# A change to a kernel

A Trainium2 kernel in raw Bass. Each change is traced through the code before it is run; then its result is given, and at the end why.

## The inputs

From the reference program:

~~~python
kernel_name = 'mk_gnn_preln_d4_gnn_r32_c6fd5d'
~~~

The reference program's inputs, by name, type and shape:

~~~text
x: float32 [3125, 64]
src: int32 [103125]
dst: int32 [103125]
edge_attr_64: float32 [103125, 64]
edge_attr_64_n2: float32 [103125, 64]
edge_type_8: int32 [103125]
edge_weight: float32 [103125]
L0_gnn_W_self: float32 [2, 64, 64]
L0_gnn_W_neigh: float32 [2, 64, 64]
L0_gnn_b_neigh: float32 [2, 64]
L1_gnn_a_mu0: float32 [64]
L1_gnn_a_ls0: float32 [64]
L1_gnn_a_mu1: float32 [64]
L1_gnn_a_ls1: float32 [64]
L1_gnn_W0: float32 [64, 64]
L1_gnn_b0: float32 [64]
L1_gnn_W1: float32 [64, 64]
L1_gnn_b1: float32 [64]
L2_gnn_W1l: float32 [64, 320]
L2_gnn_b1l: float32 [320]
L2_gnn_W1r: float32 [64, 320]
L2_gnn_b1r: float32 [320]
L2_gnn_att1: float32 [5, 64]
L2_gnn_bias1: float32 [64]
L2_gnn_W2l: float32 [64, 320]
L2_gnn_b2l: float32 [320]
L2_gnn_W2r: float32 [64, 320]
L2_gnn_b2r: float32 [320]
L2_gnn_att2: float32 [5, 64]
L2_gnn_bias2: float32 [64]
L2_gnn_Wfc: float32 [64, 64]
L2_gnn_bfc: float32 [64]
L3_gnn_W1: float32 [8, 64, 64]
L3_gnn_Q1: float32 [8, 64, 4]
L3_gnn_K1: float32 [8, 64, 4]
L3_gnn_b1: float32 [64]
L3_gnn_W2: float32 [8, 64, 64]
L3_gnn_Q2: float32 [8, 64, 4]
L3_gnn_K2: float32 [8, 64, 4]
L3_gnn_b2: float32 [64]
~~~

## The kernel

This version passes the check below. Parts that the changes do not touch are left out, as marked.

~~~python
import concourse.bass as bass
from concourse import mybir
from concourse.alu_op_type import AluOpType as ALU
from contextlib import ExitStack
F32 = mybir.dt.float32
BF16 = mybir.dt.bfloat16
I32 = mybir.dt.int32
ACT = mybir.ActivationFunctionType
AX = mybir.AxisListType.X
P = 128
N = 3125
E = 103125
D = 64
BN = 125
# ... lines 15 to 17 left out
NT = 7
NS = NT * P
EP = 125
HALF = 8
U = 2 * HALF
# ... lines 23 to 25 left out
BANK = 512
R = 8
HA = 5
HR = 4
# ... lines 30 to 33 left out
FAR = -1e30
SRC, SRC_TYPE, BLOCK, DLOC, WEIGHT, SRC_LO, SRC_HI, TYPE = range(8)
assert NCH * C >= E + NB * C and NCH % U == 0 and NS >= NCH
def build(nc, io, out):
    ctx = ExitStack()
    with ctx:
        phase = [0]
        def sb(name, shape, dt=F32, stack=ctx):
            return stack.enter_context(nc.sbuf_tensor(f"{name}_{phase[0]}", shape, dt))
# ... lines 43 to 60 left out
        pos = sb("pos", [P, P])
# ... lines 62 to 104 left out
        with st:
# ... lines 106 to 123 left out
            be = sb("be", [P, 2, NT], F32, st)
# ... lines 125 to 147 left out
            with nc.Block() as block:
# ... lines 149 to 215 left out
                def _(pe):
# ... lines 217 to 220 left out
                    for k in range(2):
                        last = nc.tensor.transpose(ps_row[0:NT, k * P:(k + 1) * P], be[:, k, :], ident[:, :])
                    last.then_inc(s_rowsT, 1)
                    pe.wait_ge(s_slotA, 1)
                    for a in range(NREC):
                        if a >= 2:
                            pe.wait_ge(s_slotC, a - 1)
                        for t in range(NT):
                            last = nc.tensor.transpose(ps_turn[:, a % 2, t * P:(t + 1) * P], fin[:, a, t, :], ident[:, :])
                        last.then_inc(s_slotT, 1)
                @block.scalar
                def _(act):
                    act.wait_ge(s_rowsT, 1)
                    nc.scalar.activation(rows7[:, :, :], ps_row[0:NT, 0:2 * P].rearrange("t (k c) -> t k c", k=2),
                                         ACT.Copy).then_inc(s_rowsC, 1)
                    for a in range(NREC):
# ... lines 237 to 240 left out
                        nc.scalar.activation(dest, ps_turn[:, a % 2, 0:NS].rearrange("p (g e) -> p g e", e=HALF), ACT.Copy).then_inc(s_slotC, 1)
                    act.wait_ge(s_x, 16 * 39)
                    for k in (1, 3):
                        last = nc.scalar.activation(e_ls[:, k, :], e_ls[:, k, :], ACT.Exp)
                    last.then_inc(s_slotC, 1)
# ... lines 246 to 329 left out
        def norm(act, dve, part_of, st_tiles):
# ... lines 331 to 339 left out
            link(v.tensor_tensor(cen[:, :, :], X[:, :, :], mean[:, :].unsqueeze(2).to_broadcast([BN, NB, D]), ALU.subtract))
# ... lines 341 to 345 left out
            link(v.tensor_tensor(cen[:, :, :], cen[:, :, :], var[:, :].unsqueeze(2).to_broadcast([BN, NB, D]), ALU.mult))
# ... lines 347 to 361 left out
        class Counted:
            def __init__(self, name, credit=0):
                self.sem, self.base, self.credit = sem(name), 0, credit
            def at(self, n):
                return self.base + self.credit + n
            def over(self, n):
                self.base += self.credit + n
        staged = [Counted(f"staged_{h}") for h in range(2)]
        gathered = [Counted(f"gathered_{j}") for j in range(U)]
# ... lines 371 to 379 stand in the diff
        z_made = Counted("z_made", 2)
        self_kept = Counted("self_scores_kept", 2)
        leaky_made = Counted("leaky_made")
        pool_seen = sem("pool_saw_stage")
        sp_seen = sem("sp_saw_stash")
        pe_seen = sem("pe_saw_stage")
# ... lines 386 to 393 left out
        def stage_half(sp, stage, i, h, others=()):
            sp.wait_ge(chunk_done.sem, chunk_done.at((i - 1) * U + HALF * (h + 1)))
# ... lines 396 to 401 left out
        def gather_loop(pool, stage, G, width, table, field):
            with pool.Fori(0, TURNS) as i:
                for h in range(2):
                    pool.wait_ge(staged[h].sem, staged[h].at(16 * i + 16))
                    pool.sem_inc(pool_seen, 1)
                    for j in range(HALF * h, HALF * (h + 1)):
                        pool.indirect_dma_start(G[:, j, 0:width], None, table,
                                                bass.IndirectOffsetOnAxis(stage[:, h, field, j % HALF:j % HALF + 1], 0)
# ... lines 410 to 416 stand in the diff
                nc.tensor.matmul(ps[:, k * BANK:(k + 1) * BANK], zero[:, 0:P], zero[:, :], start=True, stop=True)
        def sum_chunk(ps_sum, S, j, M, width, block):
            return nc.tensor.matmul(ps_sum[0:BN, bass.ds(block * P, width)], S[:, j, :], M,
                                    start=False, stop=True, skip_group_check=True)
        def sums(ps_sum, width):
            return ps_sum[0:BN, 0:NB * P].rearrange("p (b f) -> p b f", f=P)[:, :, 0:width]
        def once(name):
            return sem(f"{name}_{phase[0]}")
        dense_ready = Counted("dense_ready")
        turned_b = Counted("blocks_turned")
        copied_b = Counted("blocks_copied")
        multiplied_b = Counted("blocks_multiplied")
        taken_b = Counted("blocks_taken")
        def dense(cat, k, pieces, take, before=None, after=None, sp_program=None, between=None, act_between=None):
            phase[0] += 1
            es = ExitStack()
            with es:
# ... lines 434 to 436 left out
                with nc.Block() as block:
# ... lines 438 to 451 left out
                    def _(pe):
# ... lines 453 to 458 left out
                        for b in range(NB):
# ... lines 460 to 464 left out
                            for n, w in enumerate(pieces):
                                last = nc.tensor.matmul(ps_o[0:BN, b % 2, n, 0:w.shape[1]], catT[0:k, b % 2, 0:BN], w,
                                                        start=True, stop=True)
                            last.then_inc(multiplied_b.sem, 1)
                    @block.scalar
                    def _(act):
                        for b in range(NB):
# ... lines 472 to 474 left out
                            nc.scalar.activation(catT[0:k, b % 2, 0:BN], ps_t[0:k, b % 2, 0:BN], ACT.Copy).then_inc(copied_b.sem, 1)
# ... lines 476 to 496 left out
        def weighted_sums(SUM, hist):
            phase[0] += 1
            es = ExitStack()
            with es:
                stage = sb("stage", [P, 2, R, HALF], I32, es)
                stage_f = stage[:, :, :, :].bitcast(F32)
                G = sb("gathered_rows", [P, U, D], F32, es)
                M = sb("messages", [P, U, D + 1], F32, es)
                S = sb("onehots", [P, U, BN], F32, es)
# ... lines 506 to 509 left out
                ps_sum = pb("ps_sum", [P, 7 * BANK], F32, es)
# ... lines 511 to 513 left out
                with nc.Block() as block:
# ... lines 515 to 528 left out
                    def _(pool):
                        gather_loop(pool, stage, G, D, node_table, SRC)
                    @block.scalar
                    def _(act):
                        with act.Fori(0, TURNS) as i:
                            for h in range(2):
                                act.wait_ge(staged[h].sem, staged[h].at(16 * i + 16))
                                for j in range(HALF * h, HALF * (h + 1)):
                                    act.wait_ge(gathered[j].sem, gathered[j].at(16 * i + 16))
                                    nc.scalar.activation(M[:, j, 0:D], G[:, j, :], ACT.Copy,
                                                         scale=stage_f[:, h, WEIGHT, j % HALF:j % HALF + 1]).then_inc(msg_made.sem, 1)
                    @block.vector
                    def _(dve):
                        v = nc.vector
                        v.memset(zero[:, :], 0.0)
                        v.memset(M[:, :, D:D + 1], 1.0).then_inc(ready, 1)
                        with dve.Fori(0, TURNS) as i:
                            for h in range(2):
                                dve.wait_ge(staged[h].sem, staged[h].at(16 * i + 16))
                                if hist:
                                    for tile, field, w in ((Lo, SRC_LO, P), (Hi, SRC_HI, NB)):
                                        v.tensor_tensor(tile[:, HALF * h:HALF * (h + 1), :],
                                                        pos[:, 0:w].unsqueeze(1).to_broadcast([P, HALF, w]),
                                                        stage_f[:, h, field, :].unsqueeze(2).to_broadcast([P, HALF, w]), ALU.is_equal)
                                make_onehots(S, i, h).then_inc(onehot_made.sem, 1)
                        dve.wait_ge(finished, 1)
                        if hist:
                            v.tensor_copy(HIST[:, :], ps_hist[:, 0:NB]).then_inc(hist_made, 1)
                        link(v.tensor_copy(SUM[:, :, :], sums(ps_sum, D + 1)))
                        if hist:
# ... lines 559 to 565 stand in the diff
                        with pe.Fori(0, TURNS) as i:
                            for j in range(U):
                                h = j // HALF
                                if j % HALF == 0:
                                    pe.wait_ge(staged[h].sem, staged[h].at(16 * i + 16))
                                    pe.sem_inc(pe_seen, 1)
# ... lines 572 to 578 left out
                                pe.wait_ge(msg_made.sem, msg_made.at(i * U + j + 1))
                                sum_chunk(ps_sum, S, j, M[:, j, :], D + 1, at[j % 4]).then_inc(chunk_done.sem, 1)
# ... lines 581 to 584 left out
                msg_made.over(NCH)
                onehot_made.over(2 * TURNS)
                chunk_done.over(NCH)
        def attribute_sums(SUM, attr):
            phase[0] += 1
            es = ExitStack()
            with es:
                stage = sb("stage", [P, 2, R, HALF], I32, es)
                stage_f = stage[:, :, :, :].bitcast(F32)
                G = sb("gathered_rows", [P, U, 2 * D], F32, es)
                A = sb("attributes", [P, U, D], F32, es)
                S = sb("onehots", [P, U, BN], F32, es)
                zero = sb("zero_bank", [P, BANK], F32, es)
                ps_sum = pb("ps_sum", [P, 7 * BANK], F32, es)
                ready, finished = (once(x) for x in ("set_up", "loop_over"))
                with nc.Block() as block:
                    @block.sync
                    def _(sp):
                        with sp.Fori(0, TURNS) as i:
                            for h in range(2):
                                stage_half(sp, stage, i, h)
                                for q in range(0, HALF, 4):
                                    first = nc.values_load_multi_w_load_instructions(
                                        rows[0:1, 1, bass.ds(i * U + HALF * h + q, 4)], engines=[mybir.EngineType.SP],
# ... lines 609 to 613 left out
                    def _(pool):
                        gather_loop(pool, stage, G, D, node_table, SRC)
                    @block.vector
                    def _(dve):
                        v = nc.vector
                        v.memset(zero[:, :], 0.0).then_inc(ready, 1)
                        with dve.Fori(0, TURNS) as i:
                            for h in range(2):
                                dve.wait_ge(staged[h].sem, staged[h].at(16 * i + 16))
                                make_onehots(S, i, h).then_inc(onehot_made.sem, 1)
                                for j in range(HALF * h, HALF * (h + 1)):
                                    dve.wait_ge(gathered[j].sem, gathered[j].at(16 * i + 16))
                                    dve.wait_ge(attr_loaded[j].sem, attr_loaded[j].at(16 * i + 16))
                                    v.tensor_tensor(G[:, j, D:2 * D], G[:, j, 0:D], A[:, j, :], ALU.mult).then_inc(msg_made.sem, 1)
                        dve.wait_ge(finished, 1)
# ... lines 629 to 635 stand in the diff
                            for j in range(U):
                                h = j // HALF
                                if j % HALF == 0:
                                    pe.wait_ge(staged[h].sem, staged[h].at(16 * i + 16))
                                    pe.sem_inc(pe_seen, 1)
                                if j % 4 == 0:
# ... lines 642 to 644 left out
                                pe.wait_ge(msg_made.sem, msg_made.at(i * U + j + 1))
                                sum_chunk(ps_sum, S, j, G[:, j, :], 2 * D, at[j % 4]).then_inc(chunk_done.sem, 1)
                        nc.tensor.matmul(ps_sum[:, 6 * BANK + 3 * P:7 * BANK], zero[:, 0:P], zero[:, 0:P], start=False, stop=True,
# ... lines 648 to 650 left out
                msg_made.over(NCH)
                onehot_made.over(2 * TURNS)
                chunk_done.over(NCH)
# ... lines 654 to 745 left out
        PEN_L, PEN_R, CONT, LAST = range(4)
        ROW_L, ROW_R, ROW_C, LINK_L, LINK_R, LINK_C = range(6)
        def segments_phase():
            phase[0] += 1
            es = ExitStack()
            with es:
# ... lines 752 to 760 left out
                ends_made, ends_turned, links_made, links_turned, masks_made, masks_stored, products = (once(x) for x in (
                    "ends_made", "ends_turned", "links_made", "links_turned", "masks_made", "masks_stored", "weight_products"))
                with nc.Block() as block:
                    @block.vector
                    def _(dve):
                        v = nc.vector
                        link(v.tensor_copy(ends[:, 0, :, :], key[:, :, 0].unsqueeze(2).to_broadcast([P, NT, HA])))
                        v.tensor_copy(ends[:, 1, :, :], key[:, :, C - 1].unsqueeze(2).to_broadcast([P, NT, HA])).then_inc(ends_made, 1)
# ... lines 769 to 795 left out
                    def _(pe):
                        pe.wait_ge(ends_made, 1)
                        for k in range(2):
                            for t in range(NT):
                                last = nc.tensor.transpose(ps_r[0:HA, k, t * P:(t + 1) * P], ends[:, k, t, :], ident[:, :])
                        last.then_inc(ends_turned, 1)
                        for l in range(2):
                            for k in range(2):
                                for r in range(R):
                                    n = ((l * 2 + k) * R + r) * HR
                                    last = nc.tensor.matmul(ps_w[0:D, n:n + HR], w3t[:, l, r, :], kq[:, l, r, k, :], start=True, stop=True)
                        last.then_inc(products, 1)
                        pe.wait_ge(links_made, 1)
                        for t in range(NT):
                            last = nc.tensor.transpose(ps_c[:, t * HA:(t + 1) * HA], link_n[:, t * P:(t + 1) * P], ident[0:HA, 0:HA])
# ... lines 811 to 829 left out
        def softmax_phase(SCORE, heads, leaky, with_self):
            phase[0] += 1
            es = ExitStack()
            with es:
# ... lines 834 to 848 left out
                with nc.Block() as block:
# ... lines 850 to 855 left out
                    def _(pe):
                        for n in range(len(fields)):
                            if n >= 2:
                                pe.wait_ge(sm_copied_in.sem, sm_copied_in.at(n - 1))
                            for t in range(NT):
                                last = nc.tensor.transpose(ps_t[:, n % 2, t * P:(t + 1) * P], SCORE[:, t * P:(t + 1) * P, n], ident[:, :])
                            last.then_inc(sm_turned_in.sem, 1)
                        for n, (tile, at) in enumerate(rounds):
                            pe.wait_ge(sm_ends_made.sem, sm_ends_made.at(n + 1))
                            for t in range(NT):
                                last = nc.tensor.transpose(ps_r[0:heads, t * P:(t + 1) * P], by_chunk(tile)[:, :, t, at], ident[:, :])
                            last.then_inc(sm_ends_turned.sem, 1)
                            pe.wait_ge(sm_carry_made.sem, sm_carry_made.at(n + 1))
                            for t in range(NT):
                                last = nc.tensor.transpose(ps_c[:, t * heads:(t + 1) * heads], carry[:, t * P:(t + 1) * P],
# ... lines 871 to 873 left out
                        for n, (tile, h) in enumerate(fields):
                            if n >= 2:
                                pe.wait_ge(sm_copied_out.sem, sm_copied_out.at(n - 1))
                            for t in range(NT):
                                last = nc.tensor.transpose(ps_t[:, n % 2, t * P:(t + 1) * P], tile[:, h, t * P:(t + 1) * P], ident[:, :])
                            last.then_inc(sm_turned_out.sem, 1)
                    @block.scalar
                    def _(act):
                        for n, (tile, h) in enumerate(fields):
                            act.wait_ge(sm_turned_in.sem, sm_turned_in.at(n + 1))
                            nc.scalar.activation(tile[:, h, :], ps_t[:, n % 2, 0:NS], ACT.Copy).then_inc(sm_copied_in.sem, 1)
# ... lines 885 to 887 left out
                        for n in range(len(fields)):
                            act.wait_ge(sm_turned_out.sem, sm_turned_out.at(n + 1))
                            nc.scalar.activation(SCORE[:, :, n], ps_t[:, n % 2, 0:NS], ACT.Copy).then_inc(sm_copied_out.sem, 1)
                    @block.vector
                    def _(dve):
# ... lines 893 to 895 left out
                        def from_left(out_t, in_t, mask, op0, op1, start):
                            for h in range(heads):
                                last = v.tensor_tensor_scan(out_t[:, h, :], masks[:, mask, :], in_t[:, h, :], start, op0, op1)
                            link(last)
                        def from_right(out_t, in_t):
                            for h in range(heads):
                                last = v.tensor_tensor_scan(out_t[:, h, back], masks[:, PEN_R, back], in_t[:, h, back], FAR, ALU.add, ALU.max)
# ... lines 903 to 969 left out
        reduced = Counted("scores_reduced", 4)
        scored = Counted("scores_kept", 4)
        def turn_onehots(pe, S, ps_T, h, banks=(0, 1)):
            for k in banks:
                for q in range(4):
                    last = nc.tensor.transpose(ps_T[0:BN, k, q, :], S[:, HALF * h + 4 * k + q, :], ident_b[:, :])
                last.then_inc(turned.sem, 1)
        def copy_turned(act, ST, ps_T, i, h, k):
            act.wait_ge(turned.sem, turned.at(4 * i + 2 * h + k + 1))
            nc.scalar.activation(ST[0:BN, HALF * h + 4 * k:HALF * h + 4 * k + 4, :], ps_T[0:BN, k, 0:4, :], ACT.Copy).then_inc(turned_copied.sem, 1)
        def stash_half(act, G, width, stash, i, h):
            for j in range(HALF * h, HALF * (h + 1)):
                act.wait_ge(gathered[j].sem, gathered[j].at(16 * i + 16))
            act.dma_start(stash[bass.ds(2 * i + h, 1), :, :].rearrange("o p r -> (o p) r"),
                          G[:, HALF * h:HALF * (h + 1), 0:width].rearrange("p c f -> p (c f)")).then_inc(stashed[h].sem, 16)
        def pair_scores(SCORE, XR, l):
            phase[0] += 1
            FA = HA * D
            GW = FA + HA
            PW = FA + 2 * HA
            es = ExitStack()
            with es:
                stage = sb("stage", [P, 2, R, HALF], I32, es)
                G = sb("gathered_rows", [P, U, GW], F32, es)
                S = sb("onehots", [P, U, BN], BF16, es)
                ST = sb("onehots_turned", [P, U, P], BF16, es)
                Z = sb("z", [P, 4, 2, FA], F32, es)
                RED = sb("scores_half", [P, U, 3, HA], F32, es)
                ps_T = pb("ps_T", [P, 2, 8, P], BF16, es)
                ps_Z = pb("ps_Z", [P, 2, 2, BANK], F32, es)
                with nc.Block() as block:
                    @block.sync
                    def _(sp):
# ... lines 1003 to 1007 left out
                        with sp.Fori(0, TURNS) as i:
                            for h in range(2):
# ... lines 1010 to 1012 left out
                                sp.dma_start(stash_a[bass.ds(2 * i + h, 1), :, :].rearrange("o p r -> (o p) r"),
                                             G[:, HALF * h:HALF * (h + 1), :].rearrange("p c f -> p (c f)")).then_inc(stashed[h].sem, 16)
                                stage_next(i + 1, h)
                        for h in range(2):
                            sp.wait_ge(staged[h].sem, staged[h].at(16 * TURNS + 16))
                            sp.wait_ge(stashed[h].sem, stashed[h].at(16 * TURNS))
                    @block.gpsimd
                    def _(pool):
                        with pool.Fori(0, TURNS) as i:
                            for h in range(2):
                                pool.wait_ge(staged[h].sem, staged[h].at(16 * i + 16))
                                pool.sem_inc(pool_seen, 1)
                                pool.wait_ge(chunk_done.sem, chunk_done.at((i - 1) * U + HALF * (h + 1)))
                                pool.sem_inc(pool_seen, 1)
                                pool.wait_ge(stashed[h].sem, stashed[h].at(16 * i))
                                pool.sem_inc(pool_seen, 1)
                                for j in range(HALF * h, HALF * (h + 1)):
                                    pool.indirect_dma_start(G[:, j, :], None, xl_table,
                                                            bass.IndirectOffsetOnAxis(stage[:, h, SRC, j % HALF:j % HALF + 1], 0)
# ... lines 1032 to 1038 stand in the diff
                                pe.wait_ge(onehot_made.sem, onehot_made.at(2 * i + h + 1))
                            turn_onehots(pe, S, ps_T, h, (k,))
                        def turn(i, last_turn):
                            for h in range(2):
                                for q in range(HALF):
                                    j = HALF * h + q
                                    if q % 4 == 0:
                                        at = blocks_of(i * U + j)
                                    if q % 2 == 0:
                                        pair = 8 * i + j // 2
                                        pe.wait_ge(z_made.sem, z_made.at(pair - 1))
# ... lines 1050 to 1052 left out
                                    for k in range(3):
                                        last = nc.tensor.matmul(ps_Z[:, (j // 2) % 2, j % 2, 0:PW], ST[0:BN, j, :],
                                                                XR[:, k, bass.ds(at[q % 4] * PW, PW)], start=k == 0, stop=k == 2)
                                    if q % 2:
                                        last.then_inc(dest_made.sem, 1)
# ... lines 1058 to 1065 left out
                    def _(act):
                        def keep_self(i, p):
                            i, p = i + p // 8, p % 8
                            if p % 4 == 0:
                                act.wait_ge(scored.sem, scored.at(2 * (2 * i + p // 4 - 1)))
                            act.wait_ge(dest_made.sem, dest_made.at(8 * i + p + 1))
                            nc.scalar.activation(RED[:, 2 * p:2 * p + 2, 1:3, :], ps_Z[:, p % 2, :, FA:PW].rearrange("p c (k h) -> p c k h", h=HA),
                                                 ACT.Copy).then_inc(self_kept.sem, 1)
                        def turn(i, last_turn):
                            for p in range(8):
                                if not (last_turn and p == 7):
                                    keep_self(i, p + 1)
                                act.wait_ge(z_made.sem, z_made.at(8 * i + p + 1))
# ... lines 1079 to 1088 left out
                    def _(dve):
                        v = nc.vector
                        def onehots(i, h):
                            make_onehots(S, i, h).then_inc(onehot_made.sem, 1)
                        def add(i, p):
# ... lines 1094 to 1097 left out
                            dve.wait_ge(reduced.sem, reduced.at(8 * i + p - 3))
                            dve.wait_ge(self_kept.sem, self_kept.at(8 * i + p + 1))
                            v.tensor_tensor(Z[:, p % 4, :, :], G[:, j:j + 2, 0:FA], ps_Z[:, p % 2, :, 0:FA], ALU.add).then_inc(z_made.sem, 1)
                        def source_part(i, p):
                            i, h = i + p // 8, p % 8 // 4
                            half = slice(HALF * h, HALF * (h + 1))
                            dve.wait_ge(z_made.sem, z_made.at(8 * i + 4 * h + 4))
                            v.tensor_tensor(RED[:, half, 1, :], RED[:, half, 1, :], G[:, half, FA:GW], ALU.add).then_inc(chunk_done.sem, HALF)
                        def weigh(i, p):
                            i, p = i + p // 8, p % 8
                            dve.wait_ge(leaky_made.sem, leaky_made.at(8 * i + p + 1))
                            v.tensor_tensor(Z[:, p % 4, :, :], Z[:, p % 4, :, :],
                                            att_bc[:, l, :].unsqueeze(1).to_broadcast([P, 2, FA]), ALU.mult).then_inc(mult_made.sem, 1)
                        def reduce(i, p):
                            dve.wait_ge(scored.sem, scored.at(2 * (2 * i + p // 4 - 1)))
                            dve.wait_ge(mult_made.sem, mult_made.at(8 * i + p + 1))
                            v.tensor_reduce(RED[:, 2 * p:2 * p + 2, 0, :], Z[:, p % 4, :, :].rearrange("p c (h f) -> p c h f", f=D), AX, ALU.add).then_inc(reduced.sem, 1)
                        def score(i, h):
                            half = slice(HALF * h, HALF * (h + 1))
                            chunks = bass.ds(i * U + HALF * h, HALF)
                            dve.wait_ge(reduced.sem, reduced.at(8 * i + 4 * h + 4))
                            dve.wait_ge(chunk_done.sem, chunk_done.at(U * i + HALF * (h + 1)))
                            v.tensor_tensor(SCORE[:, chunks, 0:HA], RED[:, half, 0, :], RED[:, half, 1, :], ALU.add).then_inc(scored.sem, 1)
                            v.tensor_scalar(SCORE[:, chunks, HA:2 * HA], RED[:, half, 2, :], 1.0, None, ALU.mult).then_inc(scored.sem, 1)
# ... lines 1122 to 1145 left out
                for c in (*gathered, *stashed):
                    c.over(16 * TURNS)
                for c, n in ((onehot_made, 2 * TURNS), (chunk_done, NCH), (turned, 4 * TURNS), (turned_copied, 4 * TURNS), (dest_made, NCH // 2),
                             (z_made, NCH // 2), (self_kept, NCH // 2), (leaky_made, NCH // 2), (mult_made, NCH // 2), (reduced, NCH // 2),
                             (scored, 4 * TURNS)):
                    c.over(n)
        def relation_scores(SCORE, XQ):
            phase[0] += 1
            FR = D + HR
            es = ExitStack()
            with es:
                stage = sb("stage", [P, 2, R, HALF], I32, es)
                stage_f = stage[:, :, :, :].bitcast(F32)
                G = sb("gathered_rows", [P, U, FR], F32, es)
                S = sb("onehots", [P, U, BN], BF16, es)
                ST = sb("onehots_turned", [P, U, P], BF16, es)
# ... lines 1162 to 1166 left out
                with nc.Block() as block:
                    @block.sync
                    def _(sp):
                        with sp.Fori(0, TURNS) as i:
                            for h in range(2):
                                stage_half(sp, stage, i, h, (stashed[h],))
                        for c in stashed:
                            sp.wait_ge(c.sem, c.at(16 * TURNS))
                    @block.gpsimd
                    def _(pool):
# ... lines 1177 to 1183 stand in the diff
                                pe.wait_ge(staged[h].sem, staged[h].at(16 * i + 16))
                                pe.sem_inc(pe_seen, 1)
                                pe.wait_ge(onehot_made.sem, onehot_made.at(2 * i + h + 1))
                                turn_onehots(pe, S, ps_T, h)
                                for q in range(HALF):
# ... lines 1189 to 1193 left out
                                    for k in range(3):
                                        last = nc.tensor.matmul(ps_Q[:, h, q * R * HR:(q + 1) * R * HR], ST[0:BN, j, :],
                                                                XQ[:, k, bass.ds(at[q % 4] * (R * HR), R * HR)], start=k == 0, stop=k == 2)
                                last.then_inc(dest_made.sem, 1)
                    @block.scalar
                    def _(act):
                        with act.Fori(0, TURNS) as i:
                            for h in range(2):
                                copy_turned(act, ST, ps_T, i, h, 0)
                                copy_turned(act, ST, ps_T, i, h, 1)
                                stash_half(act, G, FR, stash_r, i, h)
                    @block.vector
                    def _(dve):
                        v = nc.vector
                        link(v.memset(SCORE[:, NCH:NS, :], 0.0))
                        with dve.Fori(0, TURNS) as i:
                            for h in range(2):
                                dve.wait_ge(staged[h].sem, staged[h].at(16 * i + 16))
                                make_onehots(S, i, h).then_inc(onehot_made.sem, 1)
                                v.tensor_tensor(T1[:, h, :, :], pos[:, 0:R].unsqueeze(1).to_broadcast([P, HALF, R]),
                                                stage_f[:, h, TYPE, :].unsqueeze(2).to_broadcast([P, HALF, R]), ALU.is_equal).then_inc(leaky_made.sem, 1)
                                dve.wait_ge(leaky_made.sem, leaky_made.at(2 * i + h + 1))
                                dve.wait_ge(dest_made.sem, dest_made.at(2 * i + h + 1))
                                v.tensor_tensor(PQ[:, h, :, :, :], ps_Q[:, h, 0:HALF * R * HR].rearrange("p (c r h) -> p c r h", r=R, h=HR),
                                                T1[:, h, :, :].unsqueeze(3).to_broadcast([P, HALF, R, HR]), ALU.mult).then_inc(mult_made.sem, 1)
                                dve.wait_ge(mult_made.sem, mult_made.at(2 * i + h + 1))
                                v.tensor_reduce(RED[:, h, :, :], PQ[:, h, :, :, :].rearrange("p c r h -> p c h r"), AX, ALU.add).then_inc(reduced.sem, 1)
                                for j in range(HALF * h, HALF * (h + 1)):
                                    dve.wait_ge(gathered[j].sem, gathered[j].at(16 * i + 16))
                                dve.wait_ge(reduced.sem, reduced.at(2 * i + h + 1))
                                v.tensor_tensor(SCORE[:, bass.ds(i * U + HALF * h, HALF), :], RED[:, h, :, :],
                                                G[:, HALF * h:HALF * (h + 1), D:FR], ALU.add).then_inc(chunk_done.sem, HALF)
                for c in (*staged, *gathered, *stashed):
                    c.over(16 * TURNS)
                for c, n in ((onehot_made, 2 * TURNS), (chunk_done, NCH), (turned, 4 * TURNS), (turned_copied, 4 * TURNS), (dest_made, 2 * TURNS),
                             (leaky_made, 2 * TURNS), (mult_made, 2 * TURNS), (reduced, 2 * TURNS)):
                    c.over(n)
        def shared_sums(SUM, SCORE, heads, width, stash, with_self):
            phase[0] += 1
            out_w = D + heads
            HT = 4
            LT = TURNS * 2 // HT
            arrived = (*loaded, *staged)
# ... lines 1237 to 1245 stand in the diff
                ps_sum = pb("ps_sum", [P, 7 * BANK], F32, es)
                ready, finished = (once(x) for x in ("set_up", "loop_over"))
                with nc.Block() as block:
                    @block.sync
                    def _(sp):
                        def load_rows(i, h):
                            sp.dma_start(G[:, HALF * h:HALF * (h + 1), :].rearrange("p c f -> p (c f)"),
                                         stash[bass.ds(HT * i + h, 1), :, :].rearrange("o p r -> (o p) r")).then_inc(arrived[h].sem, 16)
                        def turn(i):
                            for h in range(HT):
                                if with_self:
                                    sp.wait_ge(mult_made.sem, mult_made.at(HT * i + h + 1))
                                    sp.sem_inc(sp_seen, 1)
                                    sp.wait_ge(act_multiplied.sem, act_multiplied.at(2 * HALF * (HT * i + h + 1)))
                                else:
                                    sp.wait_ge(msg_made.sem, msg_made.at(HT * i + h + 1))
                                sp.sem_inc(sp_seen, 1)
                                load_rows(i + 1, h)
                        for h in range(HT):
                            load_rows(0, h)
                        with sp.Fori(0, LT - 1) as i:
                            turn(i)
                    @block.vector
                    def _(dve):
                        v = nc.vector
                        v.memset(zero[:, :], 0.0).then_inc(ready, 1)
# ... lines 1272 to 1285 stand in the diff
                                    dve.wait_ge(act_multiplied.sem, act_multiplied.at(2 * HALF * n))
                                    v.tensor_tensor(PR[:, h % 2, :, 0:2, :], PR[:, h % 2, :, 0:2, :], PR[:, h % 2, :, 2:4, :], ALU.add).then_inc(folded.sem, 1)
                                    dve.wait_ge(folded.sem, folded.at(n))
                                    v.tensor_tensor(M[:, half, 0:D], PR[:, h % 2, :, 0, :], PR[:, h % 2, :, 1, :], ALU.add).then_inc(msg_made.sem, 1)
# ... lines 1290 to 1296 stand in the diff
                    if with_self:
                        @block.scalar
# ... lines 1299 to 1321 stand in the diff
                                        pe.wait_ge(onehot_made.sem, onehot_made.at(HT * i + h + 1))
                                        pe.wait_ge(msg_made.sem, msg_made.at(HT * i + h + 1))
# ... lines 1324 to 1330 stand in the diff
                for c in arrived:
                    c.over(16 * LT)
                for c, n in ((onehot_made, 2 * TURNS), (msg_made, 2 * TURNS), (own_copied, 2 * TURNS), (chunk_done, NCH)):
                    c.over(n)
                if with_self:
                    for c in (mult_made, folded, shares_kept):
# ... lines 1337 to 1340 left out
        for l in range(2):
            FA = HA * D
            GW = FA + HA
            PW = FA + 2 * HA
            ls = ExitStack()
            with ls:
                phase[0] += 1
                SCORE = sb("score", [P, NS, 2 * HA], F32, ls)
                xs = ExitStack()
                with xs:
# ... lines 1351 to 1353 left out
                    with xt:
# ... lines 1355 to 1402 left out
                        def split(act, b):
                            def part(k, g, ready, made):
                                act.wait_ge(ready, g + 1)
                                nc.scalar.activation(parts(k, g), XRg[:, g % 2, :, :], ACT.Copy).then_inc(made, 1)
# ... lines 1407 to 1465 left out
        for l in range(2):
            FR = D + HR
            ls = ExitStack()
            with ls:
                phase[0] += 1
                SCORE = sb("score", [P, NS, HR], F32, ls)
# ... lines 1472 to 1547 left out
~~~

## The check

Each version is built for the chip and then run in the instruction-level simulator with its race detector on. The run must end, and the outputs must be finite and agree with the reference within bounds. A version can fail by a data race, a semaphore race, a deadlock, NaN or inf, wrong values, a read of memory that it has not written, or a refusal by the build. The simulator fills memory that was never written with NaN and refuses most reads of bytes that still belong to an earlier tile.

## Change 1, to the kernel above

~~~diff
--- before.py
+++ after.py
@@ -371,9 +371,9 @@
         stashed = [Counted(f"stashed_{h}", 16) for h in range(2)]
         loaded = [Counted(f"loaded_{h}") for h in range(2)]
         attr_loaded = [Counted(f"attr_loaded_{j}") for j in range(U)]
-        msg_made = Counted("messages_made")
+        msg_made = Counted("messages_made", 2)
         onehot_made = Counted("onehots_made")
-        chunk_done = Counted("chunks_done", U)
+        chunk_done = Counted("chunks_done", 2 * U)
         turned = Counted("onehots_turned")
         turned_copied = Counted("turned_copied")
         dest_made = Counted("dest_rows_made")
@@ -410,7 +410,7 @@
                                                 ).then_inc(gathered[j].sem, 16)
         def make_onehots(S, i, h, halves=2):
             return nc.vector.tensor_tensor(
-                S[:, HALF * (h % 2):HALF * (h % 2 + 1), :], pos[:, 0:BN].unsqueeze(1).to_broadcast([P, HALF, BN]),
+                S[:, HALF * h:HALF * (h + 1), :], pos[:, 0:BN].unsqueeze(1).to_broadcast([P, HALF, BN]),
                 dloc[:, bass.ds(i * halves * HALF + HALF * h, HALF)].unsqueeze(2).to_broadcast([P, HALF, BN]), ALU.is_equal)
         def zero_sums(ps, zero, banks):
             for k in range(banks):
@@ -559,7 +559,8 @@
                             link(v.tensor_copy(deg_in[:, :], SUM[:, :, D]))
                     @block.tensor
                     def _(pe):
-                        nc.tensor.nop().then_inc(chunk_done.sem, U)
+                        for c in (msg_made, chunk_done):
+                            nc.tensor.nop().then_inc(c.sem, c.credit)
                         pe.wait_ge(ready, 1)
                         zero_sums(ps_sum, zero, 7)
                         zero_sums(ps_hist, zero, 1)
@@ -629,7 +630,8 @@
                         link(v.tensor_copy(SUM[:, :, :], sums(ps_sum, 2 * D)))
                     @block.tensor
                     def _(pe):
-                        nc.tensor.nop().then_inc(chunk_done.sem, U)
+                        for c in (msg_made, chunk_done):
+                            nc.tensor.nop().then_inc(c.sem, c.credit)
                         pe.wait_ge(ready, 1)
                         zero_sums(ps_sum, zero, 7)
                         with pe.Fori(0, TURNS) as i:
@@ -1032,7 +1034,7 @@
                                                             ).then_inc(gathered[j].sem, 16)
                     @block.tensor
                     def _(pe):
-                        for c, n in ((chunk_done, U), (z_made, 2), (self_kept, 2), (reduced, 4), (scored, 4), (stashed[0], 16), (stashed[1], 16)):
+                        for c, n in ((chunk_done, 2 * U), (z_made, 2), (self_kept, 2), (reduced, 4), (scored, 4), (stashed[0], 16), (stashed[1], 16)):
                             nc.tensor.nop().then_inc(c.sem, n)
                         def turn_next(i, h, k):
                             if k == 0:
@@ -1177,7 +1179,7 @@
                         gather_loop(pool, stage, G, FR, rel_table, SRC_TYPE)
                     @block.tensor
                     def _(pe):
-                        for c, n in ((chunk_done, U), (reduced, 4), (stashed[0], 16), (stashed[1], 16)):
+                        for c, n in ((chunk_done, 2 * U), (reduced, 4), (stashed[0], 16), (stashed[1], 16)):
                             nc.tensor.nop().then_inc(c.sem, n)
                         with pe.Fori(0, TURNS) as i:
                             for h in range(2):
@@ -1237,9 +1239,10 @@
             es = ExitStack()
             with es:
                 G = sb("kept_rows", [P, HT * HALF, width], F32, es)
-                S = sb("onehots", [P, U, BN], F32, es)
-                M = sb("messages", [P, U, out_w], F32, es)
-                PR = sb("products", [P, 2, HALF, heads, D], F32, es) if with_self else None
+                S = sb("onehots", [P, HT * HALF, BN], F32, es)
+                M = sb("messages", [P, HT * HALF, out_w], F32, es)
+                PR = sb("products", [P, 2, HALF, heads - 1, D], F32, es) if with_self else None
+                PL = sb("products_last", [P, HT * HALF, D], F32, es) if with_self else None
                 SH = sb("shares_half", [P, 2, HALF, 2 * heads], F32, es) if with_self else None
                 DH = heads - 2
                 zero = sb("zero_bank", [P, BANK], F32, es)
@@ -1272,14 +1275,14 @@
                         with dve.Fori(0, LT) as i:
                             for h in range(HT):
                                 n = HT * i + h + 1
-                                mine = slice(HALF * h, HALF * (h + 1))
-                                half = slice(HALF * (h % 2), HALF * (h % 2 + 1))
+                                half = slice(HALF * h, HALF * (h + 1))
                                 share = SCORE[:, bass.ds(HALF * (HT * i + h), HALF), :]
-                                dve.wait_ge(chunk_done.sem, chunk_done.at(HALF * (HT * i + h - 1)))
+                                dve.wait_ge(chunk_done.sem, chunk_done.at(HALF * (HT * (i - 1) + h + 1)))
                                 make_onehots(S, i, h, HT).then_inc(onehot_made.sem, 1)
                                 dve.wait_ge(arrived[h].sem, arrived[h].at(16 * i + 16))
                                 if with_self:
-                                    v.tensor_tensor(PR[:, h % 2, :, 0:DH, :], G[:, mine, 0:DH * D].rearrange("p c (h f) -> p c h f", f=D),
+                                    dve.wait_ge(msg_made.sem, msg_made.at(n - 2))
+                                    v.tensor_tensor(PR[:, h % 2, :, 0:DH, :], G[:, half, 0:DH * D].rearrange("p c (h f) -> p c h f", f=D),
                                                     share[:, :, 0:DH].unsqueeze(3).to_broadcast([P, HALF, DH, D]), ALU.mult).then_inc(mult_made.sem, 1)
                                     v.tensor_scalar(M[:, half, D:out_w], share[:, :, heads:2 * heads], 1.0, None, ALU.mult).then_inc(own_copied.sem, 1)
                                     dve.wait_ge(mult_made.sem, mult_made.at(n))
@@ -1290,7 +1293,7 @@
                                 else:
                                     v.tensor_scalar(M[:, half, D:out_w], share, 1.0, None, ALU.mult).then_inc(own_copied.sem, 1)
                                     v.tensor_tensor(M[:, half, 0:D].rearrange("p c (h f) -> p c h f", h=heads),
-                                                    G[:, mine, 0:D].rearrange("p c (h f) -> p c h f", h=heads),
+                                                    G[:, half, 0:D].rearrange("p c (h f) -> p c h f", h=heads),
                                                     share.unsqueeze(3).to_broadcast([P, HALF, heads, D // heads]), ALU.mult).then_inc(msg_made.sem, 1)
                         dve.wait_ge(finished, 1)
                         link(v.tensor_copy(SUM[:, :, :], sums(ps_sum, out_w)))
@@ -1299,23 +1302,26 @@
                         def _(act):
                             with act.Fori(0, LT) as i:
                                 for h in range(HT):
-                                    act.wait_ge(chunk_done.sem, chunk_done.at(HALF * (HT * i + h - 1)))
+                                    act.wait_ge(msg_made.sem, msg_made.at(HT * i + h - 1))
+                                    act.wait_ge(chunk_done.sem, chunk_done.at(HALF * (HT * (i - 1) + h + 1)))
                                     nc.scalar.activation(SH[:, h % 2, :, :], SCORE[:, bass.ds(HALF * (HT * i + h), HALF), :], ACT.Copy).then_inc(shares_kept.sem, 1)
                                     act.wait_ge(shares_kept.sem, shares_kept.at(HT * i + h + 1))
                                     act.wait_ge(arrived[h].sem, arrived[h].at(16 * i + 16))
                                     for q in range(HALF):
                                         for k in range(DH, heads):
-                                            nc.scalar.activation(PR[:, h % 2, q, k, :], G[:, HALF * h + q, k * D:(k + 1) * D], ACT.Copy,
+                                            product = PR[:, h % 2, q, k, :] if k < heads - 1 else PL[:, HALF * h + q, :]
+                                            nc.scalar.activation(product, G[:, HALF * h + q, k * D:(k + 1) * D], ACT.Copy,
                                                                  scale=SH[:, h % 2, q, k:k + 1]).then_inc(act_multiplied.sem, 1)
                     @block.tensor
                     def _(pe):
-                        nc.tensor.nop().then_inc(chunk_done.sem, U)
+                        for c in (msg_made, chunk_done):
+                            nc.tensor.nop().then_inc(c.sem, c.credit)
                         pe.wait_ge(ready, 1)
                         zero_sums(ps_sum, zero, 7)
                         with pe.Fori(0, LT) as i:
                             for h in range(HT):
                                 for q in range(HALF):
-                                    j = HALF * (h % 2) + q
+                                    j = HALF * h + q
                                     if q % 4 == 0:
                                         at = blocks_of(HALF * (HT * i + h) + q)
                                     if q == 0:
@@ -1324,7 +1330,7 @@
                                         pe.wait_ge(own_copied.sem, own_copied.at(HT * i + h + 1))
                                     last = sum_chunk(ps_sum, S, j, M[:, j, :], out_w, at[q % 4])
                                     if with_self:
-                                        last = sum_chunk(ps_sum, S, j, PR[:, h % 2, q, heads - 1, :], D, at[q % 4])
+                                        last = sum_chunk(ps_sum, S, j, PL[:, j, :], D, at[q % 4])
                                     last.then_inc(chunk_done.sem, 1)
                         nc.tensor.matmul(ps_sum[:, 6 * BANK + 3 * P:7 * BANK], zero[:, 0:P], zero[:, 0:P], start=False, stop=True,
                                          skip_group_check=True).then_inc(finished, 1)
~~~

### Trace

**Step 1. The hunks.**
- Counters: `msg_made` gets credit 2 and `chunk_done` goes from credit `U` (16) to `2 * U` (32).
- `make_onehots`: the S slice uses `h` in place of `h % 2`.
- `weighted_sums`, `attribute_sums`: PE nops now add `c.credit` to `msg_made`, then to `chunk_done`.
- `pair_scores`, `relation_scores`: the `chunk_done` nop adds `2 * U`.
- `shared_sums` buffers: S and M have 32 slots, PR holds `heads - 1` heads, and new PL is `[P, 32, D]`.
- `shared_sums` DVE: later `chunk_done` wait, new `msg_made.at(n - 2)` wait, `mine` replaced by `half`.
- `shared_sums` ACT: a `msg_made` wait is added, the `chunk_done` wait moves back, and the last head goes to PL.
- `shared_sums` PE: two nops, `j = HALF * h + q`, and the second matmul reads PL.

**Step 2. Do the bases stay in step with the real values?** `at(n)` is base + credit + n and `over(n)` adds credit + n. Each phase that calls `over` on a counter must therefore add its credit once. `weighted_sums` and `attribute_sums` call `msg_made.over(NCH)` and `chunk_done.over(NCH)`, and their nops add 2 and 32. `pair_scores` and `relation_scores` list `chunk_done` but not `msg_made`, and their nops add 32 to `chunk_done` only. `shared_sums` lists both and adds both. The five agree, so no base drifts.

**Step 3. Can a wait on `msg_made` be met by the wrong increments?** Now PE and another engine both increment it. If ACT in `weighted_sums` could increment before the PE nop, the order would be open.
- ACT first waits `staged[0]`. That comes from `stage_half`, which waits `chunk_done.at((0 - 1) * 16 + 8)`, i.e. base + 32 - 8 = base + 24.
- Only the PE nop of 32 can meet that, because PE's own chunk increments need a message first.
- The loop `for c in (msg_made, chunk_done)` issues the `msg_made` nop earlier on the same sequencer. The chain is msg nop, chunk nop, SP wait, staging, ACT, increment.

SP's program in `weighted_sums` is left out, but every staging through `stage_half` carries this wait. `attribute_sums` shows `stage_half(sp, stage, i, h)`, and DVE waits `staged[h]` before its products. In `shared_sums`, DVE's first wait is `chunk_done.at(HALF * (4 * (-1) + 0 + 1))`, base + 32 - 24 = base + 8, which again only the later nop meets. All increments of `msg_made` follow its nop.

**Step 4. The larger credit in the score phases.** With 32 added and 32 in `at`, a wait still asks for n real increments. Pool's `(i - 1) * U + HALF * (h + 1)` at i=0 gives base + 24 and base + 32, both met by the nop. At i=1, h=0 it gives base + 40, the first 8. DVE adds `HALF` to `chunk_done` after waits on `z_made` (pair) or `dest_made` (relation), which PE work feeds after its nops. Meaning is unchanged there.

**Step 5. `make_onehots` with plain `h`.** In `weighted_sums`, `attribute_sums` and `relation_scores` h is 0 or 1, so the slice is the same. In `shared_sums` h runs to 3, slice 24:32 of a 32-slot S. In `pair_scores` the calls of `onehots(i, h)` are left out. `turn_onehots` indexes `S[:, HALF * h + 4 * k + q, :]` without a modulus, which fits h in 0 and 1, but the calls themselves cannot be seen.

**Step 6. S and M in `shared_sums`.** The sizes are NCH = 832 (104 halves), on the smallest count that the assert allows. DVE at (i, h) writes slots 8h to 8h+7 after `chunk_done.at(HALF * (HT * (i - 1) + h + 1))`.
- At i=0 the values are base + 8, 16, 24, 32, all met by the nop.
- At i=1, h=0 it needs 8 chunks, exactly half 0, the last reader of slots 0 to 7.
- At i=1, h=3 it needs 32 chunks.
- The last trip has the same distance of four halves.

PE reads `j = HALF * h + q`, the same slots, and increments after the PL matmul, the second of each pair. The Trainium skill states that matmuls complete in program order, so that increment covers both reads. Reuse is closed.

**Step 7. PR, two slots.** Does the weaker `chunk_done` wait leave PR exposed? DVE writes `PR[:, h % 2, :, 0:DH, :]` after `msg_made.at(n - 2)`: n=1 gives base + 1 and n=2 base + 2, both covered by the nop; n=3 gives base + 3, the completion of half 1's M write. That M write reads `PR[..., 0]` and `PR[..., 1]` and followed `folded.at(n)`, so the fold also finished. ACT writes `PR[:, h % 2, q, 3, :]` after `msg_made.at(HT * i + h - 1)`, the same n - 2. PE no longer reads PR, so no PE wait is owed. The exposure is not there.

**Step 8. SH, two slots.** ACT rewrites `SH[:, h % 2]` while its own earlier activations read it as scale. Message n - 2 followed `act_multiplied.at(2 * HALF * (n - 2))`, 16 per half, which is 8 q times k in {3, 4}. Both kinds increment it, PL writes included, so every reader has completed.

**Step 9. PL: written before read, and not overwritten early?** ACT fills `PL[:, HALF * h + q, :]` at k = 4. DVE waits `act_multiplied.at(2 * HALF * n)` before the fold, then increments `msg_made`, which PE waits for before `sum_chunk(... PL[:, j, :] ...)`. All 8 q slots are written. Overwriting waits for the half four back, as in step 6. The operand is F32 SBUF, 64 columns, beside an F32 S, legal for a matmul.

**Step 10. Arithmetic.** The fold adds heads 2:4 onto 0:2, in bounds of PR's 4. M takes the sum of four heads and PL adds the fifth through PSUM. All five heads count once.

**Step 11. Deadlock.** DVE at n needs chunks of n - 4 and message n - 2, ACT needs the same, and PE needs half n. SP's reload needs `mult_made` and `act_multiplied`, or `msg_made` at n. Every dependence points backwards. `nop` increments need only `ready`'s predecessors, as they stand before `pe.wait_ge(ready, 1)`.

**Step 12. Space.** With five heads S grows 8000 B, M 4416, PL 8192, and PR shrinks 4096: about 16.5 KB. The phase tiles come to about 94 KB if rows are 325 wide, beside SCORE's 35,840 B. The persistent tiles are left out, so no total can be formed. `pair_scores` already holds about 40 KB of tiles beside an XR of about 50 KB if that is bf16, a similar load.

**Step 13. Weighing.** No fault was found in the printed lines. The riskiest new access is ACT's early write into PR and PL; `act.wait_ge(msg_made.sem, msg_made.at(HT * i + h - 1))` and the `chunk_done` wait after it close it. What remains is unseen space and the hidden `onehots` calls. The forecast is a pass.

Verdict before the run: it passes the check (chance of passing: 88 in 100).

### Result

The version passed the check.

## Why change 1 passed

A near version failed with a semaphore race:

~~~text
SemaphoreRace: DVE (I-12699) increments semaphore 159:messages_made from 3552 to 3553 and is not ordered after SP (I-12560)'s wait for it >= 3551, which can be met by PE (I-12735) (incremented it to 3550) and also by this update: on hardware the wait may pass after either.
~~~

From that version to this one:

~~~diff
--- before.py
+++ after.py
@@ -560,5 +560,5 @@
                     @block.tensor
                     def _(pe):
-                        for c in (chunk_done, msg_made):
+                        for c in (msg_made, chunk_done):
                             nc.tensor.nop().then_inc(c.sem, c.credit)
                         pe.wait_ge(ready, 1)
@@ -631,5 +631,5 @@
                     @block.tensor
                     def _(pe):
-                        for c in (chunk_done, msg_made):
+                        for c in (msg_made, chunk_done):
                             nc.tensor.nop().then_inc(c.sem, c.credit)
                         pe.wait_ge(ready, 1)
@@ -1315,5 +1315,5 @@
                     @block.tensor
                     def _(pe):
-                        for c in (chunk_done, msg_made):
+                        for c in (msg_made, chunk_done):
                             nc.tensor.nop().then_inc(c.sem, c.credit)
                         pe.wait_ge(ready, 1)
~~~

The easiest place to break was the new credit on `msg_made`: PE now adds 2 while DVE adds 1 per half, and SP waits on the same semaphore. `for c in (msg_made, chunk_done):` keeps it right. In `shared_sums`, DVE's first wait is `chunk_done` at its base + 8, which needs the second nop. The `msg_made` nop therefore precedes every message.

The near version had the two names swapped. The message's 3550 less the credit of 2 gives a base of 3548. SP's wait for 3551 is `msg_made.at(HT * i + h + 1)` at i = 0, h = 0, which stands in the branch without self. There DVE has no `msg_made` wait of its own. For h = 0, 1, 2 its `chunk_done` waits are base + 8, 16 and 24, all met by the chunk nop. So three messages could arrive before the late credit: 3548 + 3 = 3551. The third is the named update, 3552 to 3553, and SP could pass on either set.

The rule comes from the message: a wait must not be meetable by an increment that it did not count and that is ordered neither after the wait nor after the increments that it counted. For the buffers, DVE's `chunk_done` wait four halves back guards S and M, ACT's guards PL, and the `msg_made` waits two halves back guard PR and SH.

On a chip. No chip run of this version is shown, and a pass in the simulator leaves that open.

The trace in hindsight. The forecast was right. Step 3 decided it: it asked whether a wrong increment could meet a `msg_made` wait and closed that with the order of the two nops, although it did not follow SP's wait in the branch without self, which the near run names. Step 11 is false in "`nop` increments need only `ready`'s predecessors": the nops stand before `pe.wait_ge(ready, 1)`, so they need nothing of `ready`. Step 1 is false in "later `chunk_done` wait": DVE's wait moves back from two halves to four, as ACT's does, and step 7 rightly calls it weaker. Step 6's 832 was a guess, since C is left out; 4 × 834 + 2 × 106 = 3548 makes it likely. Step 3's `weighted_sums` chain, step 5's `onehots` calls and step 12's space rested on left-out lines. The pass settles the last two for the build and simulator.

To carry over. When a counter that producers increment is also given a starting credit by another engine, and an engine not already ordered after the credit waits for a value that needs it, check that the credit is ordered before every producer's increment that could meet the wait in its place and that the wait neither counts nor precedes, for instance by issuing it ahead of the credit that releases the producer.
